# A change to a kernel

A Trainium2 kernel in raw Bass. Each change is traced through the code before it is run; then its result is given, and at the end why.

## The inputs

The reference program's inputs, by name, type and shape:

~~~text
x: float32 [1250, 768]
src: int32 [20000]
dst: int32 [20000]
edge_type_3: int32 [20000]
L0_gnn_W: float32 [768, 768]
L0_gnn_b: float32 [768]
L1_gnn_W1: float32 [3, 768, 768]
L1_gnn_q1: float32 [768, 4]
L1_gnn_k1: float32 [768, 4]
L1_gnn_b1: float32 [768]
L1_gnn_W2: float32 [3, 768, 768]
L1_gnn_q2: float32 [768, 1]
L1_gnn_k2: float32 [768, 1]
L1_gnn_b2: float32 [768]
~~~

## The kernel

This version passes the check below. Parts that the changes do not touch are left out, as marked.

~~~python
from contextlib import ExitStack
import concourse.bass as bass
from concourse import mybir
ALU = mybir.AluOpType
ACT = mybir.ActivationFunctionType
AX = mybir.AxisListType
F32 = mybir.dt.float32
BF16 = mybir.dt.bfloat16
F16 = mybir.dt.float16
I32 = mybir.dt.int32
ds = bass.ds
P = 128
N = 1250
E = 20000
D = 768
R = 3
NT = (N + P - 1) // P
NP_ = NT * P
KT = D // P
LAST = N - (NT - 1) * P
EP, EC = 125, 160
assert EP * EC == E
PAIR = 2 * P
MAXPAIRS = (E + NT * (PAIR - 1)) // PAIR
PAIRS_STEP = 3
NPAIR = R * NT * PAIRS_STEP
KB = 2 * PAIRS_STEP
SPREAD = 4
SPREAD_BANK = 2
MAX_AT = (1, 3, 5, 7, 8, 9)
MAX_STEPS = (R - 1) * len(MAX_AT)
SQ, SM = 32, 8
assert MAX_STEPS >= NT and len(MAX_AT) % 2 == 0
assert NPAIR >= MAXPAIRS + 2
T = 2 * NPAIR
HALF = D // 2
RING = 3
ROW = D + 4
ROUND = 12582912.0
NEG = -1.5e38
EPS_LN = 1e-5
EPS_Z = 1e-16
SLOPE = 0.2
def gnn_kernel(nc, x, src, dst, edge_type, W0, b0, W1, q1, k1, b1, W2, q2, k2, b2, out, debug=None):
    HEADS = {1: 4, 2: 1}
    Wd = {1: W1, 2: W2}
    qd = {1: q1, 2: q2}
    kd = {1: k1, 2: k2}
    bd = {0: b0, 1: b1, 2: b2}
    WIDTH = {0: D + 1, 1: D + HEADS[1], 2: D + HEADS[2]}
    rows = {l: nc.dram_tensor(f"rows{l}", [NP_ if l == 0 else R * NP_, WIDTH[l]], F32).ap() for l in (0, 1, 2)}
    keys = {l: nc.dram_tensor(f"keys{l}", [R * NP_, HEADS[l]], F32).ap() for l in (1, 2)}
    with ExitStack() as ctx:
        def sb(name, shape, dt=F32):
            return ctx.enter_context(nc.sbuf_tensor(name, shape, dt))
        def sem(name):
            return ctx.enter_context(nc.semaphore(name))
        ps = ctx.enter_context(nc.psum_tensor("ps", [P, 8, 512], F32))
# ... lines 59 to 61 left out
        wreg = sb("wreg", [P, 2, KT, D])
        hw0 = wreg[:, :, :, :].rearrange("p a k d -> p (a k d)")[:, 0:NT * D].rearrange("p (t d) -> p t d", t=NT)
        stT = sb("stT", [P, (T + 2 * (SPREAD - 1)) * P], BF16)
        ring = sb("ring", [P, 2 * RING, ROW])
        ringf = ring[:, :, :].rearrange("p a d -> p (a d)")
        w0s = ringf[:, 0:KT * D].rearrange("p (k d) -> p k d", k=KT)
        hn = sb("hn", [P, 2, D])
        stage = sb("stage", [P, 2, ROW])
        zw = sb("zw", [P, 2, 2, 4, P])
# ... lines 71 to 76 left out
        at = [0]
        def temp(words, dt=F32, parts=P):
            v = stf[0:parts, at[0]:at[0] + words]
            at[0] += words
            assert at[0] <= T * P // 2
            return v if dt == F32 else v.bitcast(dt)
# ... lines 83 to 85 left out
        dloc = temp(EC, F32, EP)
        t_a = temp(EC, F32, EP)
        t_b = temp(EC, F32, EP)
        field1 = temp(EC, F32, EP)
        field2 = temp(EC, F32, EP)
        slot_hi = temp(EC, F32, EP)
        slot_lo = temp(EC, F32, EP)
        bucket = temp(NT * EC // 2, BF16, EP).rearrange("p (j c) -> p j c", j=NT)
        cumA = temp(NT * EC // 2, BF16, EP).rearrange("p (j c) -> p j c", j=NT)
        cumB = temp(NT * EC // 2, BF16, EP).rearrange("p (j c) -> p j c", j=NT)
        wpos = temp(NT * EC, F32, EP).rearrange("p (j c) -> p j c", j=NT)
        upper = temp(P, F32, EP)
        ones = temp(P, F32, EP)
        rowtot = temp(NT, F32, EP)
        PB = 4
        oh_lo = temp(PB * P // 2, F16, EP).rearrange("p (b c) -> p b c", b=PB)
        oh_tg = temp(PB * P // 2, F16, EP).rearrange("p (b c) -> p b c", b=PB)
        oh_hi = temp(PB * T, F16, EP).rearrange("p (b f c) -> p b f c", b=PB, f=2)
        wt = [temp(D) for _ in range(2)]
        iota_f = sb("iota_f", [P, T])
        iota_h = sb("iota_h", [P, T], F16)
        iota_p = sb("iota_p", [P, 1])
        ident = sb("ident", [P, P])
        ident16 = sb("ident16", [P, P], BF16)
        zero16 = sb("zero16", [P, 512], BF16)
        half = sb("half", [P, NT])
        wqk = {l: sb(f"wqk{l}", [P, KT, 2, R * HEADS[l]]) for l in (1, 2)}
        qk = {l: sb(f"qk{l}", [P, KT, 2, HEADS[l]]) for l in (1, 2)}
        al = sb("al", [P, T * 4])
        fields = al[:, 0:2 * T].rearrange("p (f c) -> p f c", f=2)
        t_r = al[:, 2 * T:3 * T]
        t_s = al[:, 3 * T:4 * T]
        tl = sb("tl", [P, T])
        idx0 = sb("idx0", [P, T], I32)
# ... lines 120 to 146 left out
        rz = sb("rz", [P, 4])
        qe = ringf[:, 0:T * R * 4]
        s_x = [sem(f"s_x{i}") for i in range(4)]
        s_edges = sem("s_edges")
        s_w0 = sem("s_w0")
        s_qk = sem("s_qk")
        s_bias = [sem(f"s_bias{i}") for i in range(3)]
        wprep_in = [sem("wprep_in0"), sem("wprep_in1")]
        consts = sem("consts")
        pool_c = sem("pool_c")
        xpad = sem("xpad")
        t_ready, t_free = sem("t_ready"), sem("t_free")
        wt_used = sem("wt_used")
        wq_copied = sem("wq_copied")
        ranks_in, ranks_out = sem("ranks_in"), sem("ranks_out")
        bounds_ready = sem("bounds_ready")
        perm_in, perm_free = sem("perm_in"), sem("perm_free")
# ... lines 164 to 176 left out
        turn = sem("turn")
# ... lines 178 to 204 left out
        al_ready, e_ready = sem("al_ready"), sem("e_ready")
        elu_in, elu_exp = sem("elu_in"), sem("elu_exp")
        rows_go = {l: sem(f"rows_go{l}") for l in (1, 2)}
        o_ready = sem("o_ready")
        s_out = sem("s_out")
        s_dbg = sem("s_dbg")
        NW = 2 * R * KT
        tbank = [2 * (n % 2) for n in range(NW + NT)] + [4 + 2 * (n % 2) for n in range(2 * NT)]
        def tbuf(n):
            return psf[:, tbank[n] * 512:tbank[n] * 512 + D]
        def load_bounds(eng):
            eng.wait_ge(bounds_ready, 1)
            return [0] + [eng.value_load(bounds[0:1, j:j + 1], min_val=j, max_val=MAXPAIRS) for j in range(1, NT + 1)]
# ... lines 218 to 220 left out
        def _(sp):
            for a, v in enumerate((src, dst, edge_type)):
                sp.dma_start(e_i[:, a, :], v.rearrange("(p c) -> p c", p=EP)).then_inc(s_edges, 16)
            for n in range(3):
                sp.dma_start(xs[:, 3 * n:3 * n + 3, :],
                             x[3 * n * P:(3 * n + 3) * P, :].rearrange("(t p) d -> p t d", p=P)).then_inc(s_x[n], 16)
            sp.wait_ge(xpad, 1)
            sp.dma_start(xs[0:LAST, NT - 1, :], x[(NT - 1) * P:N, :]).then_inc(s_x[3], 16)
            for l in (1, 2):
                for a, v in enumerate((qd[l], kd[l])):
                    with nc.allow_non_contiguous_dma(reason="small vectors"):
                        sp.dma_start(qk[l][:, :, a, :], v.rearrange("(t p) h -> p t h", p=P)).then_inc(s_qk, 16)
            sp.dma_start(bias[:, :], bd[0].partition_broadcast(P)).then_inc(s_bias[0], 16)
            n = 0
            for l in (1, 2):
                for r in range(R):
                    if n >= 2:
                        sp.wait_ge(wt_used, (n - 1) * KT)
                    sp.dma_start(wreg[:, n % 2, :, :], Wd[l][r].rearrange("(k p) n -> p k n", p=P)).then_inc(wprep_in[n % 2], 16)
                    n += 1
                    if n == 2:
                        sp.dma_start(w0s, W0.rearrange("(k p) n -> p k n", p=P)).then_inc(s_w0, 16)
            for nt in range(NT):
                sp.wait_ge(hw_ready, 2 * nt + 2)
                sp.dma_start(rows[0][nt * P:(nt + 1) * P, 0:D], hw0[:, nt, :]).then_inc(s_rows0, 16)
            sp.wait_ge(dinv_ready, 1)
            with nc.allow_non_contiguous_dma(reason="one column"):
                sp.dma_start(rows[0].rearrange("(t p) d -> p t d", p=P)[:, :, D:D + 1], dinv[:, :].unsqueeze(2)).then_inc(s_rows0, 16)
            bnd = load_bounds(sp)
            groups = (bnd[NT] + (RING - 1)) // RING
            def relay(l):
                sp.sem_inc(g_in[l], 1)
                with sp.Fori(0, groups) as g:
                    for s in range(2 * RING):
                        sp.wait_ge(g_sem[l][s], 16 * (g + 1))
                        sp.sem_inc(g_in[l], 1)
            relay(0)
            def load_weights(l, r):
                sp.dma_start(wreg[:, r % 2, :, :], Wd[l][r].rearrange("(k p) n -> p k n", p=P)).then_inc(s_wb[l][r % 2], 16)
            sp.wait_ge(x1_ready, NT)
            sp.dma_start(bias[:, :], bd[1].partition_broadcast(P)).then_inc(s_bias[1], 16)
            for l in (1, 2):
                if l == 1:
# ... lines 264 to 269 left out
                for r in range(R):
                    with nc.allow_non_contiguous_dma(reason="rows of keys"):
                        sp.dma_start(keys[l][r * NP_:(r + 1) * NP_, :].rearrange("(t p) h -> p t h", p=P),
                                     kst[:, r, :, 0:HEADS[l]]).then_inc(s_keys, 16)
                for r in range(R):
                    for nt in range(NT):
# ... lines 276 to 282 left out
                        sp.wait_ge(stage_in[l], 4 + 2 * n + 2)
                        sp.dma_start(rows[l][r * NP_ + nt * P:r * NP_ + (nt + 1) * P, :], stage[:, nt % 2, 0:WIDTH[l]]).then_inc(stage_out[l][nt % 2], 16)
                if l == 1:
                    load_weights(2, 0)
                    load_weights(2, 1)
                relay(l)
                if l == 1:
                    sp.wait_ge(hn_ready, 3 * NT)
                    sp.dma_start(bias[:, :], bd[2].partition_broadcast(P)).then_inc(s_bias[2], 16)
            for j in range(NT):
                n = P if j < NT - 1 else LAST
# ... lines 294 to 302 left out
        def _(pool):
            nc.gpsimd.iota(iota_f[:, :], [[1, T]], base=0, channel_multiplier=0, allow_small_or_imprecise_dtypes=True).then_inc(pool_c, 1)
            nc.gpsimd.iota(iota_h[:, :], [[1, T]], base=0, channel_multiplier=0, allow_small_or_imprecise_dtypes=True).then_inc(pool_c, 1)
            nc.gpsimd.iota(iota_p[:, :], [[0, 1]], base=0, channel_multiplier=1, allow_small_or_imprecise_dtypes=True).then_inc(pool_c, 1)
            nc.gpsimd.memset(half[:, :], -0.5).then_inc(pool_c, 1)
            nc.gpsimd.memset(zero16[:, :], 0.0).then_inc(pool_c, 1)
            nc.gpsimd.memset(ones[:, :], 1.0).then_inc(pool_c, 1)
            nc.gpsimd.memset(idxr[:, T:T + KB], 0).then_inc(pool_c, 1)
            pool.wait_ge(pool_c, 7)
            pool.wait_ge(var_ready, 1)
            nc.gpsimd.tensor_tensor(rstd[:, :], vare[:, :], half[:, :], ALU.pow).then_inc(rstd_ready, 1)
            pool.wait_ge(deg_ready, 1)
            nc.gpsimd.tensor_tensor(dinv[:, :], deg[:, :], half[:, :], ALU.pow).then_inc(dinv_ready, 1)
            bnd = load_bounds(pool)
            groups = (bnd[NT] + (RING - 1)) // RING
            def gather_rows(l, idx, ix0):
                with pool.Fori(0, groups) as g:
                    pool.wait_ge(g_in[l], 2 * RING * g + 1)
                    nc.gpsimd.tensor_copy(idxs[:, :], idx[:, ds(g * (2 * RING), 2 * RING)]).then_inc(ix, 1)
                    pool.wait_ge(ix, g + (ix0 + 1))
                    pool.sem_inc(turn, 1)
                    for s in range(2 * RING):
                        if s % 2 == 0:
                            pool.wait_ge(w_used[l], g * (2 * RING) + (s + 2))
                            pool.sem_inc(turn, 1)
                        nc.gpsimd.indirect_dma_start(ring[:, s, 0:WIDTH[l]], None, rows[l], bass.IndirectOffsetOnAxis(idxs[:, s:s + 1], 0)).then_inc(g_sem[l][s], 16)
            pool.wait_ge(slots_ready, 1)
            pool.wait_ge(s_rows0, 16 * (NT + 1))
            gather_rows(0, idx0, 0)
            pool.wait_ge(var_ready, 2)
            nc.gpsimd.tensor_tensor(rstd[:, :], vare[:, :], half[:, :], ALU.pow).then_inc(rstd_ready, 1)
            ix_count = groups
            kix_count = 0
            for l in (1, 2):
                H = HEADS[l]
                batches2 = (bnd[NT] + (2 * PAIRS_STEP - 1)) // (2 * PAIRS_STEP)
                def ask_keys(hf, batch, n):
                    nc.gpsimd.tensor_copy(kidx[:, hf, :], idxr[:, ds(batch * KB, KB)]).then_inc(k_ix, 1)
                    pool.wait_ge(k_ix, n)
                    pool.sem_inc(turn, 1)
                    for s in range(KB):
                        nc.gpsimd.indirect_dma_start(kb[:, hf, s, 0:H], None, keys[l], bass.IndirectOffsetOnAxis(kidx[:, hf, s:s + 1], 0)).then_inc(k_in[l][hf], 16)
                def score(hf, g):
                    batch = 2 * g + hf
                    pool.wait_ge(k_in[l][hf], 16 * KB * g + 16 * KB)
                    nc.gpsimd.tensor_tensor(atmp[:, 0:KB * H].rearrange("p (c h) -> p c h", h=H), qs[:, ds(batch * (KB * H), KB * H)].rearrange("p (c h) -> p c h", h=H), kb[:, hf, :, 0:H], ALU.add).then_inc(k_used[l], 1)
                    pool.wait_ge(k_used[l], batch + 1)
                    nc.gpsimd.tensor_scalar(btmp[:, 0:KB * H], atmp[:, 0:KB * H], 0.0, SLOPE, ALU.min, ALU.mult).then_inc(b_used[l], 1)
                    nc.gpsimd.tensor_scalar(ctmp[:, 0:KB * H], atmp[:, 0:KB * H], 0.0, None, ALU.max).then_inc(b_used[l], 1)
                    pool.wait_ge(b_used[l], 2 * batch + 2)
                    nc.gpsimd.tensor_tensor(al[:, ds(batch * (KB * H), KB * H)], btmp[:, 0:KB * H], ctmp[:, 0:KB * H], ALU.add).then_inc(al_step[l], PAIRS_STEP)
                    pool.wait_ge(al_step[l], PAIRS_STEP * batch + PAIRS_STEP)
                pool.wait_ge(s_keys, 16 * R * l)
                ask_keys(0, 0, kix_count + 1)
                pool.wait_ge(qs_ready, l)
                with pool.Fori(0, batches2) as g:
                    ask_keys(1, 2 * g + 1, kix_count + (2 * g + 2))
                    score(0, g)
                    ask_keys(0, 2 * g + 2, kix_count + (2 * g + 3))
                    score(1, g)
                pool.wait_ge(k_in[l][0], 16 * KB * batches2 + 16 * KB)
                kix_count = kix_count + (2 * batches2 + 1)
                for hf in range(2):
                    pool.wait_ge(stage_out[l][hf], 16 * R * NT // 2)
                pool.wait_ge(rows_go[l], 1)
                gather_rows(l, idxr, ix_count)
                ix_count = ix_count + groups
        @block.scalar
        def _(act):
            def copy_t(n, out_ap, func=ACT.Copy):
                act.wait_ge(t_ready, n + 1)
                return nc.scalar.activation(out_ap, tbuf(n), func)
            for n in range(NW):
                if n >= 2:
                    act.wait_ge(wt_used, n - 1)
                copy_t(n, wt[n % 2]).then_inc(t_free, 1)
            for l in (1, 2):
                act.wait_ge(wt_used, l * R * KT)
                nc.scalar.activation(wqk[l][:, :, :, :],
                                     ps[:, 3 + l, 0:KT * 2 * R * HEADS[l]].rearrange("p (k a q) -> p k a q", k=KT, a=2), ACT.Copy).then_inc(wq_copied, 1)
            for nt in range(NT):
                n = NW + nt
                copy_t(n, hT[:, :, nt * P:(nt + 1) * P], ACT.Relu).then_inc(t_free, 1)
                if nt >= 1:
                    for h in range(2):
                        act.wait_ge(p_ready, 2 * (nt - 1) + h + 1)
                        nc.scalar.activation(hw0[:, nt - 1, h * HALF:(h + 1) * HALF], ps[:, 4 + h, 0:HALF], ACT.Copy).then_inc(hw_ready, 1)
            for h in range(2):
                act.wait_ge(p_ready, 2 * (NT - 1) + h + 1)
                nc.scalar.activation(hw0[:, NT - 1, h * HALF:(h + 1) * HALF], ps[:, 4 + h, 0:HALF], ACT.Copy).then_inc(hw_ready, 1)
            bnd = load_bounds(act)
            act.wait_ge(perm_in, EC)
            for k in range(2 * (SPREAD - 1)):
                nc.scalar.activation(stT[:, ds(bnd[NT] * PAIR + k * P, P)], zero16[:, 0:P], ACT.Copy).then_inc(st_tail, 1)
            with act.Fori(0, bnd[NT]) as i:
                act.wait_ge(st_ready, i + 2)
                nc.scalar.activation(stT[:, ds(i * PAIR, PAIR)], ps[:, ds(i % 2 + 6, 1), 0:P].bitcast(BF16), ACT.Copy).then_inc(st_copied, 1)
            for l in (1, 2):
                H = HEADS[l]
                if l == 1:
                    for nt in range(NT):
                        copy_t(NW + NT + nt, hT[:, :, nt * P:(nt + 1) * P], ACT.Relu).then_inc(t_free, 1)
                for r in range(R):
                    for nt in range(NT):
                        b = nt % 2
                        if r * NT + nt >= 2:
                            act.wait_ge(stage_out[l][b], r * (16 * NT // 2) + 16 * (nt // 2))
                        for h in range(2):
                            act.wait_ge(p_ready, r * (2 * NT) + (2 * NT * (1 + R * (l - 1)) + 2 * nt + h + 1))
                            if H == 4:
                                o = stage[:, b, h * 2 * (HALF // 2 + 1):(h + 1) * 2 * (HALF // 2 + 1)].rearrange("p (a c) -> p a c", a=2)[:, :, 0:HALF // 2]
                                i_ = ps[:, 2 * b + h, 0:HALF].rearrange("p (a c) -> p a c", a=2)
                            else:
                                o = stage[:, b, h * HALF:(h + 1) * HALF]
                                i_ = ps[:, 2 * b + h, 0:HALF]
                            nc.scalar.activation(o, i_, ACT.Copy).then_inc(stage_in[l], 1)
                act.wait_ge(al_ready, l)
                nc.scalar.activation(al[:, 0:T * H], me[:, 0:T * H], ACT.Exp).then_inc(e_ready, 1)
                if l == 1:
                    for j in range(NT):
                        act.wait_ge(elu_in, j + 1)
                        nc.scalar.activation(etmp[:, :], etmp[:, :], ACT.Exp).then_inc(elu_exp, 1)
                        if j >= 1:
                            copy_t(NW + 2 * NT + j - 1, hT[:, :, (j - 1) * P:j * P]).then_inc(t_free, 1)
                    copy_t(NW + 3 * NT - 1, hT[:, :, (NT - 1) * P:NT * P]).then_inc(t_free, 1)
        @block.vector
        def _(dve):
            chain = [0]
            def link(ins):
                chain[0] += 1
                ins.then_inc(dve_c, 1)
                dve.wait_ge(dve_c, chain[0])
            V = nc.vector
            V.memset(xs[96:P, NT - 1, :], 0.0).then_inc(xpad, 1)
            dve.wait_ge(pool_c, 7)
            V.tensor_scalar(ident[:, :], iota_f[:, 0:P], iota_p[:, 0:1], None, ALU.is_equal).then_inc(consts, 1)
            V.tensor_scalar(ident16[:, :], iota_f[:, 0:P], iota_p[:, 0:1], None, ALU.is_equal).then_inc(consts, 1)
            V.tensor_scalar(upper[:, :], iota_f[0:EP, 0:P], iota_p[0:EP, 0:1], None, ALU.is_gt).then_inc(consts, 1)
            V.memset(stage[:, :, :], 1.0).then_inc(consts, 1)
            dve.wait_ge(s_edges, 48)
            link(V.tensor_copy(e_f, e_i))
            link(V.tensor_scalar(t_a, e_f[:, 1, :], 1.0 / P, -(P / 2 - 0.5) / P, ALU.mult, ALU.add))
            link(V.tensor_scalar(t_b, t_a, ROUND, None, ALU.add))
            link(V.tensor_scalar(dtile, t_b, -ROUND, None, ALU.add))
            link(V.scalar_tensor_tensor(dloc, dtile, -float(P), e_f[:, 1, :], ALU.mult, ALU.add))
# ... lines 448 to 458 left out
            cum = a
            V.tensor_copy(rowtot, cum[:, :, EC - 1]).then_inc(ranks_in, 1)
            dve.wait_ge(ranks_out, 1)
            link(V.tensor_scalar(cnt[:, :], ps[:, 7, NT:2 * NT], 1.0 / PAIR, (PAIR / 2 - 0.5) / PAIR, ALU.mult, ALU.add))
            link(V.tensor_scalar(tot[:, :], cnt[:, :], ROUND, None, ALU.add))
# ... lines 464 to 475 left out
            link(V.tensor_tensor(wpos, wpos, bucket, ALU.mult))
            link(V.tensor_reduce(t_a, wpos.rearrange("p j c -> p c j"), AX.X, ALU.add))
            link(V.tensor_scalar(t_b, t_a, 1.0 / P, -(P / 2 - 0.5) / P, ALU.mult, ALU.add))
            link(V.tensor_scalar(t_b, t_b, ROUND, None, ALU.add))
            link(V.tensor_scalar(slot_hi, t_b, -ROUND, None, ALU.add))
            link(V.scalar_tensor_tensor(slot_lo, slot_hi, -float(P), t_a, ALU.mult, ALU.add))
            dve.wait_ge(ranks_out, 1)
            def moments(j):
                V.bn_stats(stats[:, 0, :], xs[:, j, 0:HALF])
                link(V.bn_stats(stats[:, 1, :], xs[:, j, HALF:D]))
                link(V.bn_aggr(mv[:, j, :], stats[:, :, :].rearrange("p a c -> p (a c)")))
            for j in range(NT):
                if j % 3 == 0:
                    dve.wait_ge(s_x[j // 3], 16)
                if j == NT - 1:
                    dve.wait_ge(xpad, 1)
                moments(j)
            V.tensor_scalar(vare[:, :], mv[:, :, 1], EPS_LN, None, ALU.add).then_inc(var_ready, 1)
            dve.wait_ge(rstd_ready, 1)
            def edge_columns(c0):
                for b in range(PB):
                    dve.wait_ge(perm_free, c0 + (b + 1))
                    V.tensor_scalar(oh_lo[:, b, :], iota_h[0:EP, 0:P], slot_lo[:, ds(c0 + b, 1)], None, ALU.is_equal)
                    V.tensor_scalar(oh_tg[:, b, :], iota_h[0:EP, 0:P], dloc[:, ds(c0 + b, 1)], None, ALU.is_equal)
                    V.tensor_scalar(oh_hi[:, b, 0, :], iota_h[0:EP, :], slot_hi[:, ds(c0 + b, 1)], field1[:, ds(c0 + b, 1)], ALU.is_equal, ALU.mult)
                    V.tensor_scalar(oh_hi[:, b, 1, :], iota_h[0:EP, :], slot_hi[:, ds(c0 + b, 1)], field2[:, ds(c0 + b, 1)], ALU.is_equal, ALU.mult).then_inc(perm_in, 1)
            for j in range(NT):
                if j >= 2:
                    dve.wait_ge(t_ready, NW + j - 1)
                V.tensor_scalar(hn[:, j % 2, :], xs[:, j, :], mv[:, j, 0:1], rstd[:, j:j + 1], ALU.subtract, ALU.mult).then_inc(hn_ready, 1)
                with dve.Fori(j * (EC // NT // PB), (j + 1) * (EC // NT // PB)) as c:
                    edge_columns(PB * c)
            dve.wait_ge(perm_free, EC + PB)
            V.tensor_scalar(deg[:, :], ps[:, 7, 0:NT], 1.0, None, ALU.add).then_inc(deg_ready, 1)
            link(V.tensor_copy(fields[:, :, :], ps[:, 6, 0:2 * T].rearrange("p (f c) -> p f c", f=2)))
            link(V.tensor_scalar(t_s[:, :], fields[:, 0, :], -1.0, 0.0, ALU.add, ALU.max))
            V.tensor_copy(idx0[:, :], t_s[:, :])
            link(V.tensor_scalar(t_r[:, :], fields[:, 1, :], 1.0 / P, -(P / 2 + 0.5) / P, ALU.mult, ALU.add))
# ... lines 514 to 525 left out
            def finish0(j):
                dve.wait_ge(w_used[0], 2 * bnd[j + 1] + 2 * RING)
                if j == 0:
                    dve.wait_ge(dinv_ready, 1)
                    dve.wait_ge(s_bias[0], 16)
                bk = 2 * (j % 2)
                link(V.scalar_tensor_tensor(etmp[:, :].rearrange("p (a c) -> p a c", a=2), hw0[:, j, :].rearrange("p (a c) -> p a c", a=2), dinv[:, j:j + 1], ps[:, bk:bk + 2, 0:HALF], ALU.mult, ALU.add))
                dve.sem_inc(acc_free[0], 1)
                link(V.scalar_tensor_tensor(xs[:, j, :], etmp[:, :], dinv[:, j:j + 1], xs[:, j, :], ALU.mult, ALU.add))
                V.tensor_tensor(xs[:, j, :], xs[:, j, :], bias[:, :], ALU.add).then_inc(x1_ready, 1)
                dve.wait_ge(x1_ready, j + 1)
                moments(j)
            for j in range(NT):
                with dve.Fori(bnd[j], bnd[j + 1]) as i:
                    for b in range(2):
                        t = 2 * i + b
                        if b == 0:
                            dve.wait_ge(st_ready, i + 1)
                        V.tensor_scalar(s16[:, b, :], iota_h[:, 0:P], tl[:, ds(t, 1)], None, ALU.is_equal).then_inc(o16_in, 1)
                        dve.wait_ge(g_in[0], t + 2)
                        dve.wait_ge(w_used[0], t + (2 * RING - 1))
                        V.tensor_scalar(zw[:, 0, b, 0, :], iota_f[:, 0:P], tl[:, ds(t, 1)], ring[:, ds((i % RING) * 2 + b, 1), D:D + 1].rearrange("p a c -> p (a c)"), ALU.is_equal, ALU.mult).then_inc(w_in[0], 1)
                if j >= 1:
                    finish0(j - 1)
            finish0(NT - 1)
            V.tensor_scalar(vare[:, :], mv[:, :, 1], EPS_LN, None, ALU.add).then_inc(var_ready, 1)
            def spread_banks(width, stride):
                per = 512 // stride
                for a in range(-(-NPAIR // per)):
                    n = min(per, NPAIR - a * per)
                    c = (SPREAD_BANK + a) * 512
                    v = psf[:, c:c + n * stride].rearrange("p (i x) -> p i x", x=stride)[:, :, 0:2 * width]
                    yield 2 * a * per, 2 * n, v
            for l in (1, 2):
                H = HEADS[l]
                if l == 1:
                    dve.wait_ge(rstd_ready, 2)
                    for j in range(NT):
                        dve.wait_ge(t_ready, NW + NT + j - 1)
                        V.tensor_scalar(hn[:, j % 2, :], xs[:, j, :], mv[:, j, 0:1], rstd[:, j:j + 1], ALU.subtract, ALU.mult).then_inc(hn_ready, 1)
                if l == 2:
                    dve.wait_ge(s_keys, 16 * R)
# ... lines 568 to 590 left out
                def maxima(j):
                    bk = 4 + 2 * (j % 2)
                    dve.wait_ge(z_done[l], j + 1)
                    V.tensor_reduce(mx[:, j, 0:H], psf[:, bk * 512:bk * 512 + 2 * H * P].rearrange("p (b h e) -> p h b e", b=2, h=H), AX.XY, ALU.max).then_inc(z_read[l], 1)
                def mask(i, b):
                    V.tensor_scalar(negm[:, ds(i % 2, 1), b, :].rearrange("p a c -> p (a c)"), iota_f[:, 0:P], tl[:, ds(2 * i + b, 1)], NEG, ALU.not_equal, ALU.mult).then_inc(nm_step[l], 1)
                dve.sem_inc(m_chain[l], 1)
                for b in range(2):
                    V.tensor_scalar(negm[:, 0, b, :], iota_f[:, 0:P], tl[:, b:b + 1], NEG, ALU.not_equal, ALU.mult).then_inc(nm_step[l], 1)
                for j in range(NT):
                    run = zw[:, j % 2, :, 0:H, :]
# ... lines 602 to 634 left out
                def finish(j):
# ... lines 636 to 639 left out
                    W = HALF // 2 + 1
                    if l == 1:
                        zs = ps[:, bk:bk + 2, 0:2 * W].rearrange("p a (b c) -> p a b c", b=2)[:, :, :, W - 1]
                        link(V.tensor_scalar(z[:, 0:4].rearrange("p (a b) -> p a b", a=2), zs, EPS_Z, None, ALU.add))
                        link(V.reciprocal(rz[:, :], z[:, :]))
                        dve.wait_ge(t_ready, NW + 2 * NT + j - 1)
                        for h in range(4):
                            o = slice(h * (D // 4), (h + 1) * (D // 4))
# ... lines 648 to 673 left out
        def _(pe):
            mm = nc.tensor.matmul
            def transposes(n, tile):
                for k in range(KT):
                    last = nc.tensor.transpose(tbuf(n)[:, k * P:(k + 1) * P], tile(k), ident[:, :])
                last.then_inc(t_ready, 1)
            pe.wait_ge(consts, 4)
            pe.wait_ge(s_qk, 64)
            tiles = [(l, r, k) for l in (1, 2) for r in range(R) for k in range(KT)]
            def wq_tile(n):
                l, r, k = tiles[n]
                H = HEADS[l]
                pe.wait_ge(t_free, n + 1)
                o = ps[:, 3 + l, 0:KT * 2 * R * H].rearrange("p (k a r h) -> p k a r h", k=KT, a=2, r=R)[:, k, :, r, :]
                for f in range(KT):
                    last = mm(o, wt[n % 2][:, f * P:(f + 1) * P], qk[l][:, f, :, :], start=(f == 0), stop=(f == KT - 1))
                last.then_inc(wt_used, 1)
            for n, (l, r, k) in enumerate(tiles):
                if n >= 2:
                    pe.wait_ge(t_free, n - 1)
                if k == 0:
                    pe.wait_ge(wprep_in[(n // KT) % 2], 16 * (n // KT // 2 + 1))
                transposes(n, lambda f: wreg[:, (n // KT) % 2, k, f * P:(f + 1) * P])
                if n >= 1:
                    wq_tile(n - 1)
            wq_tile(NW - 1)
            pe.wait_ge(ranks_in, 1)
            mm(ps[:, 7, 0:NT], upper[:, :], rowtot, start=True, stop=True)
            mm(ps[:, 7, NT:2 * NT], ones[:, :], rowtot, start=True, stop=True).then_inc(ranks_out, 1)
            pe.wait_ge(s_w0, 16)
            pe.wait_ge(wq_copied, 2)
            pe.sem_inc(perm_free, PB)
            for nt in range(NT):
                n = NW + nt
                pe.wait_ge(hn_ready, nt + 1)
                pe.wait_ge(t_free, n - 1)
                for k in range(KT):
                    last = nc.tensor.transpose(tbuf(n)[:, k * P:(k + 1) * P], hn[:, nt % 2, k * P:(k + 1) * P], ident[:, :])
                last.then_inc(t_ready, 1)
                if nt == 0:
                    pe.wait_ge(perm_in, 1)
                    mm(ps[:, 6, 0:2 * T], zero16[0:EP, 0:P], zero16[0:EP, 0:2 * T], start=True, stop=False, skip_group_check=True)
                    mm(ps[:, 7, 0:NT], zero16[0:EP, 0:P], zero16[0:EP, 0:NT], start=True, stop=False, skip_group_check=True)
                with pe.Fori(nt * (EC // NT // PB), (nt + 1) * (EC // NT // PB)) as g:
                    c = PB * g
                    for b in range(PB):
                        pe.wait_ge(perm_in, c + (b + 1))
                        mm(ps[:, 6, 0:2 * T], oh_lo[:, b, :], oh_hi[:, b, :, :].rearrange("p f c -> p (f c)"), start=False, stop=False, skip_group_check=True)
                        mm(ps[:, 7, 0:NT], oh_tg[:, b, :], bucket[:, :, ds(c + b, 1)].rearrange("p j c -> p (j c)"), start=False, stop=False, skip_group_check=True).then_inc(perm_free, 1)
                pe.wait_ge(t_free, n + 1)
                for h in range(2):
                    if nt >= 1:
                        pe.wait_ge(hw_ready, 2 * (nt - 1) + h + 1)
                    for k in range(KT):
                        last = mm(ps[:, 4 + h, 0:HALF], hT[:, k, nt * P:(nt + 1) * P], w0s[:, k, h * HALF:(h + 1) * HALF], start=(k == 0), stop=(k == KT - 1))
                    last.then_inc(p_ready, 1)
            bnd = load_bounds(pe)
            def open_acc(l, j):
                if j >= 2:
                    pe.wait_ge(acc_free[l], j - 1)
                for a in range(2):
                    mm(ps[:, 2 * (j % 2) + a, 0:HALF + 2], zero16[:, 0:P], zero16[:, 0:HALF + 2], start=True, stop=False, skip_group_check=True)
            def spread(parts, width, stride, done):
                first = SPREAD_BANK * 512
                for a in range(-(-NPAIR * stride // 512)):
                    mm(psf[:, first + a * 512:first + (a + 1) * 512], zero16[:, 0:P], zero16[:, 0:512], start=True, stop=True)
                for j in range(NT):
                    with pe.Fori(bnd[j], bnd[j + 1], SPREAD) as i:
                        for k in range(2 * SPREAD):
                            for part in range(3):
                                last = mm(psf[:, ds(i * stride + (first + k // 2 * stride + k % 2 * width), width)], stT[:, ds(i * PAIR + k * P, P)], parts[:, j, part, 0:width], start=(part == 0), stop=(part == 2))
                last.then_inc(done, 1)
# ... lines 746 to 761 left out
            for l in (1, 2):
                H = HEADS[l]
                if l == 1:
                    pe.wait_ge(st_copied, bnd[NT] + 2)
                    for nt in range(NT):
# ... lines 767 to 771 left out
                        last.then_inc(t_ready, 1)
                pe.wait_ge(t_free, NW + (l + 1) * NT)
                pe.wait_ge(acc_free[l - 1], NT)
                for nt in range(NT):
# ... lines 776 to 784 left out
                def project(r, nt):
                    for h in range(2):
                        pe.wait_ge(stage_in[l], r * (2 * NT) + (2 * nt + h + 1))
                        for k in range(KT):
                            o = ds(r % 2, 1)
                            last = mm(ps[:, 2 * (nt % 2) + h, 0:HALF], hT[:, k, nt * P:(nt + 1) * P], wreg[:, o, k, h * HALF:(h + 1) * HALF].rearrange("p o c -> p (o c)"), start=(k == 0), stop=(k == KT - 1))
                        last.then_inc(p_ready, 1)
# ... lines 792 to 813 left out
                for j in range(NT + 1):
                    if j < NT:
                        open_acc(l, j)
                        with pe.Fori(bnd[j], bnd[j + 1]) as i:
                            for b in range(2):
# ... lines 819 to 821 left out
                                W = HALF // 2 + 1
# ... lines 823 to 837 left out
_INS = ['x', 'src', 'dst', 'edge_type_3', 'L0_gnn_W', 'L0_gnn_b', 'L1_gnn_W1', 'L1_gnn_q1', 'L1_gnn_k1', 'L1_gnn_b1',
        'L1_gnn_W2', 'L1_gnn_q2', 'L1_gnn_k2', 'L1_gnn_b2']
def kernel(**inputs):
# ... lines 841 to 846 left out
    for name in _INS:
        a = _np.ascontiguousarray(inputs[name])
        arrays[f"in_{name}"] = a
        args.append(nc.dram_tensor(f"in_{name}", a.shape, _mybir.dt.from_np(a.dtype), kind="ExternalInput").ap())
    out = nc.dram_tensor("out_x", (N, D), F32, kind="ExternalOutput").ap()
# ... lines 852 to 855 left out
~~~

## The check

Each version is built for the chip and then run in the instruction-level simulator with its race detector on. The run must end, and the outputs must be finite and agree with the reference within bounds. A version can fail by a data race, a semaphore race, a deadlock, NaN or inf, wrong values, a read of memory that it has not written, or a refusal by the build. The simulator fills memory that was never written with NaN and refuses most reads of bytes that still belong to an earlier tile. The race detector takes semaphore waits and drains, with what follows from them, as order. Queue order serves between TensorE's matmuls and transposes, except in the row-tile case below; on another engine it does not order a compute instruction's write after an earlier compute instruction's read, whatever the distance. It also counts as data races, when nothing orders them, two engines on one PSUM bank and 32-partition quadrant, reads included; two matmuls from different row tiles of one tiling mode into one bank and quadrant; and two Pool instructions in which different Q7 cores both read or both write the same 16 partitions, the cores being counted from each operand's start partition. A wait on an engine's compute instruction covers its earlier compute instructions. Most reads of SBUF or PSUM bytes last written under another tensor's name are refused, padding included.

## Change 1, to the kernel above

~~~diff
--- before.py
+++ after.py
@@ -36,6 +36,8 @@
 HALF = D // 2
 RING = 3
 ROW = D + 4
+GROUPS_W = {3: 2, 7: 2, 11: 1, 14: 1}
+GROUPS_P = (2, 2, 2, 2, 1, 1, 1, 1, 1, 1)
 ROUND = 12582912.0
 NEG = -1.5e38
 EPS_LN = 1e-5
@@ -97,10 +99,11 @@
         upper = temp(P, F32, EP)
         ones = temp(P, F32, EP)
         rowtot = temp(NT, F32, EP)
-        PB = 4
+        PB = 8
         oh_lo = temp(PB * P // 2, F16, EP).rearrange("p (b c) -> p b c", b=PB)
         oh_tg = temp(PB * P // 2, F16, EP).rearrange("p (b c) -> p b c", b=PB)
         oh_hi = temp(PB * T, F16, EP).rearrange("p (b f c) -> p b f c", b=PB, f=2)
+        dcol = temp(PB, F32, EP)
         wt = [temp(D) for _ in range(2)]
         iota_f = sb("iota_f", [P, T])
         iota_h = sb("iota_h", [P, T], F16)
@@ -110,7 +113,8 @@
         zero16 = sb("zero16", [P, 512], BF16)
         half = sb("half", [P, NT])
         wqk = {l: sb(f"wqk{l}", [P, KT, 2, R * HEADS[l]]) for l in (1, 2)}
-        qk = {l: sb(f"qk{l}", [P, KT, 2, HEADS[l]]) for l in (1, 2)}
+        qk1 = sb("qk1", [P, KT, 2, HEADS[1]])
+        qkb = zw[:, :, :, :, :].rearrange("p a b h c -> p (a b h c)")[:, 0:2 * D].rearrange("p (a d) -> p a d", a=2)
         al = sb("al", [P, T * 4])
         fields = al[:, 0:2 * T].rearrange("p (f c) -> p f c", f=2)
         t_r = al[:, 2 * T:3 * T]
@@ -150,6 +154,12 @@
         s_edges = sem("s_edges")
         s_w0 = sem("s_w0")
         s_qk = sem("s_qk")
+        s_qkb = sem("s_qkb")
+        wq2_done = sem("wq2_done")
+        ttr = sem("ttr")
+        tg_in = sem("tg_in")
+        dcol_in = sem("dcol_in")
+        slots_f = sem("slots_f")
         s_bias = [sem(f"s_bias{i}") for i in range(3)]
         wprep_in = [sem("wprep_in0"), sem("wprep_in1")]
         consts = sem("consts")
@@ -208,7 +218,7 @@
         o_ready = sem("o_ready")
         s_out = sem("s_out")
         s_dbg = sem("s_dbg")
-        NW = 2 * R * KT
+        NW = R * KT
         tbank = [2 * (n % 2) for n in range(NW + NT)] + [4 + 2 * (n % 2) for n in range(2 * NT)]
         def tbuf(n):
             return psf[:, tbank[n] * 512:tbank[n] * 512 + D]
@@ -226,20 +236,24 @@
                              x[3 * n * P:(3 * n + 3) * P, :].rearrange("(t p) d -> p t d", p=P)).then_inc(s_x[n], 16)
             sp.wait_ge(xpad, 1)
             sp.dma_start(xs[0:LAST, NT - 1, :], x[(NT - 1) * P:N, :]).then_inc(s_x[3], 16)
-            for l in (1, 2):
-                for a, v in enumerate((qd[l], kd[l])):
-                    with nc.allow_non_contiguous_dma(reason="small vectors"):
-                        sp.dma_start(qk[l][:, :, a, :], v.rearrange("(t p) h -> p t h", p=P)).then_inc(s_qk, 16)
+            for a, v in enumerate((qd[1], kd[1])):
+                with nc.allow_non_contiguous_dma(reason="small vectors"):
+                    sp.dma_start(qk1[:, :, a, :], v.rearrange("(t p) h -> p t h", p=P)).then_inc(s_qk, 16)
+            def prepare_load(l, r, buf):
+                sp.dma_start(wreg[:, buf, :, :], Wd[l][r].rearrange("(k p) n -> p k n", p=P)).then_inc(wprep_in[buf], 16)
+            prepare_load(1, 0, 0)
+            prepare_load(1, 1, 1)
+            for a, v in enumerate((qd[2], kd[2])):
+                sp.dma_start(qkb[:, a, :], v.rearrange("d o -> (d o)").partition_broadcast(P)).then_inc(s_qkb, 16)
             sp.dma_start(bias[:, :], bd[0].partition_broadcast(P)).then_inc(s_bias[0], 16)
-            n = 0
-            for l in (1, 2):
-                for r in range(R):
-                    if n >= 2:
-                        sp.wait_ge(wt_used, (n - 1) * KT)
-                    sp.dma_start(wreg[:, n % 2, :, :], Wd[l][r].rearrange("(k p) n -> p k n", p=P)).then_inc(wprep_in[n % 2], 16)
-                    n += 1
-                    if n == 2:
-                        sp.dma_start(w0s, W0.rearrange("(k p) n -> p k n", p=P)).then_inc(s_w0, 16)
+            sp.wait_ge(wt_used, KT)
+            prepare_load(1, 2, 0)
+            sp.dma_start(w0s, W0.rearrange("(k p) n -> p k n", p=P)).then_inc(s_w0, 16)
+            sp.wait_ge(wt_used, 2 * KT)
+            prepare_load(2, 0, 1)
+            for r in (1, 2):
+                sp.wait_ge(wq2_done, r)
+                prepare_load(2, r, 1)
             for nt in range(NT):
                 sp.wait_ge(hw_ready, 2 * nt + 2)
                 sp.dma_start(rows[0][nt * P:(nt + 1) * P, 0:D], hw0[:, nt, :]).then_inc(s_rows0, 16)
@@ -311,6 +325,17 @@
             pool.wait_ge(pool_c, 7)
             pool.wait_ge(var_ready, 1)
             nc.gpsimd.tensor_tensor(rstd[:, :], vare[:, :], half[:, :], ALU.pow).then_inc(rstd_ready, 1)
+            pool.wait_ge(slots_f, 1)
+            pool.sem_inc(tg_in, 1)
+            with pool.Fori(0, EC // PB) as g:
+                pool.wait_ge(tg_in, g * PB + 1)
+                nc.gpsimd.tensor_copy(dcol[:, :], dloc[:, ds(g * PB, PB)]).then_inc(dcol_in, 1)
+                pool.wait_ge(dcol_in, g + 1)
+                pool.sem_inc(turn, 1)
+                for b in range(PB):
+                    pool.wait_ge(perm_free, g * PB + (b + 1))
+                    pool.sem_inc(turn, 1)
+                    nc.gpsimd.tensor_scalar(oh_tg[:, b, :], iota_h[0:EP, 0:P], dcol[:, b:b + 1], None, ALU.is_equal).then_inc(tg_in, 1)
             pool.wait_ge(deg_ready, 1)
             nc.gpsimd.tensor_tensor(dinv[:, :], deg[:, :], half[:, :], ALU.pow).then_inc(dinv_ready, 1)
             bnd = load_bounds(pool)
@@ -347,6 +372,7 @@
                     pool.wait_ge(k_in[l][hf], 16 * KB * g + 16 * KB)
                     nc.gpsimd.tensor_tensor(atmp[:, 0:KB * H].rearrange("p (c h) -> p c h", h=H), qs[:, ds(batch * (KB * H), KB * H)].rearrange("p (c h) -> p c h", h=H), kb[:, hf, :, 0:H], ALU.add).then_inc(k_used[l], 1)
                     pool.wait_ge(k_used[l], batch + 1)
+                    pool.sem_inc(turn, 1)
                     nc.gpsimd.tensor_scalar(btmp[:, 0:KB * H], atmp[:, 0:KB * H], 0.0, SLOPE, ALU.min, ALU.mult).then_inc(b_used[l], 1)
                     nc.gpsimd.tensor_scalar(ctmp[:, 0:KB * H], atmp[:, 0:KB * H], 0.0, None, ALU.max).then_inc(b_used[l], 1)
                     pool.wait_ge(b_used[l], 2 * batch + 2)
@@ -361,6 +387,7 @@
                     ask_keys(0, 2 * g + 2, kix_count + (2 * g + 3))
                     score(1, g)
                 pool.wait_ge(k_in[l][0], 16 * KB * batches2 + 16 * KB)
+                pool.sem_inc(turn, 1)
                 kix_count = kix_count + (2 * batches2 + 1)
                 for hf in range(2):
                     pool.wait_ge(stage_out[l][hf], 16 * R * NT // 2)
@@ -376,10 +403,8 @@
                 if n >= 2:
                     act.wait_ge(wt_used, n - 1)
                 copy_t(n, wt[n % 2]).then_inc(t_free, 1)
-            for l in (1, 2):
-                act.wait_ge(wt_used, l * R * KT)
-                nc.scalar.activation(wqk[l][:, :, :, :],
-                                     ps[:, 3 + l, 0:KT * 2 * R * HEADS[l]].rearrange("p (k a q) -> p k a q", k=KT, a=2), ACT.Copy).then_inc(wq_copied, 1)
+            act.wait_ge(wt_used, NW)
+            nc.scalar.activation(wqk[1][:, :, :, :], ps[:, 4, 0:KT * 2 * R * HEADS[1]].rearrange("p (k a q) -> p k a q", k=KT, a=2), ACT.Copy).then_inc(wq_copied, 1)
             for nt in range(NT):
                 n = NW + nt
                 copy_t(n, hT[:, :, nt * P:(nt + 1) * P], ACT.Relu).then_inc(t_free, 1)
@@ -438,7 +463,6 @@
             V.tensor_scalar(ident[:, :], iota_f[:, 0:P], iota_p[:, 0:1], None, ALU.is_equal).then_inc(consts, 1)
             V.tensor_scalar(ident16[:, :], iota_f[:, 0:P], iota_p[:, 0:1], None, ALU.is_equal).then_inc(consts, 1)
             V.tensor_scalar(upper[:, :], iota_f[0:EP, 0:P], iota_p[0:EP, 0:1], None, ALU.is_gt).then_inc(consts, 1)
-            V.memset(stage[:, :, :], 1.0).then_inc(consts, 1)
             dve.wait_ge(s_edges, 48)
             link(V.tensor_copy(e_f, e_i))
             link(V.tensor_scalar(t_a, e_f[:, 1, :], 1.0 / P, -(P / 2 - 0.5) / P, ALU.mult, ALU.add))
@@ -479,7 +503,7 @@
             link(V.tensor_scalar(t_b, t_b, ROUND, None, ALU.add))
             link(V.tensor_scalar(slot_hi, t_b, -ROUND, None, ALU.add))
             link(V.scalar_tensor_tensor(slot_lo, slot_hi, -float(P), t_a, ALU.mult, ALU.add))
-            dve.wait_ge(ranks_out, 1)
+            dve.sem_inc(slots_f, 1)
             def moments(j):
                 V.bn_stats(stats[:, 0, :], xs[:, j, 0:HALF])
                 link(V.bn_stats(stats[:, 1, :], xs[:, j, HALF:D]))
@@ -492,19 +516,37 @@
                 moments(j)
             V.tensor_scalar(vare[:, :], mv[:, :, 1], EPS_LN, None, ALU.add).then_inc(var_ready, 1)
             dve.wait_ge(rstd_ready, 1)
-            def edge_columns(c0):
-                for b in range(PB):
-                    dve.wait_ge(perm_free, c0 + (b + 1))
-                    V.tensor_scalar(oh_lo[:, b, :], iota_h[0:EP, 0:P], slot_lo[:, ds(c0 + b, 1)], None, ALU.is_equal)
-                    V.tensor_scalar(oh_tg[:, b, :], iota_h[0:EP, 0:P], dloc[:, ds(c0 + b, 1)], None, ALU.is_equal)
-                    V.tensor_scalar(oh_hi[:, b, 0, :], iota_h[0:EP, :], slot_hi[:, ds(c0 + b, 1)], field1[:, ds(c0 + b, 1)], ALU.is_equal, ALU.mult)
-                    V.tensor_scalar(oh_hi[:, b, 1, :], iota_h[0:EP, :], slot_hi[:, ds(c0 + b, 1)], field2[:, ds(c0 + b, 1)], ALU.is_equal, ALU.mult).then_inc(perm_in, 1)
+            def edge_groups(first, count):
+                with dve.Fori(first, first + count) as g:
+                    for b in range(PB):
+                        c = ds(g * PB + b, 1)
+                        dve.wait_ge(perm_free, g * PB + (b + 1))
+                        V.tensor_scalar(oh_lo[:, b, :], iota_h[0:EP, 0:P], slot_lo[:, c], None, ALU.is_equal)
+                        V.tensor_scalar(oh_hi[:, b, 0, :], iota_h[0:EP, :], slot_hi[:, c], field1[:, c], ALU.is_equal, ALU.mult)
+                        V.tensor_scalar(oh_hi[:, b, 1, :], iota_h[0:EP, :], slot_hi[:, c], field2[:, c], ALU.is_equal, ALU.mult).then_inc(perm_in, 1)
+            def prepare(r):
+                dve.wait_ge(wprep_in[1], 16 * (2 + r))
+                if r == 0:
+                    dve.wait_ge(s_qkb, 32)
+                for k in range(KT):
+                    for a in range(2):
+                        n = (r * KT + k) * 2 + a
+                        if n >= 2:
+                            dve.wait_ge(ttr, n - 1)
+                        V.tensor_tensor_reduce(stage[:, a, 0:D], wreg[:, 1, k, :], qkb[:, a, :], 1.0, 0.0, ALU.mult, ALU.add, wqk[2][:, k, a, r:r + 1]).then_inc(ttr, 1)
+                dve.wait_ge(ttr, 2 * KT * (r + 1))
+                dve.sem_inc(wq2_done, 1)
+            sorted_ = sum(GROUPS_W.values())
+            edge_groups(0, sorted_)
             for j in range(NT):
                 if j >= 2:
                     dve.wait_ge(t_ready, NW + j - 1)
                 V.tensor_scalar(hn[:, j % 2, :], xs[:, j, :], mv[:, j, 0:1], rstd[:, j:j + 1], ALU.subtract, ALU.mult).then_inc(hn_ready, 1)
-                with dve.Fori(j * (EC // NT // PB), (j + 1) * (EC // NT // PB)) as c:
-                    edge_columns(PB * c)
+                edge_groups(sorted_, GROUPS_P[j])
+                sorted_ += GROUPS_P[j]
+                if j < R:
+                    prepare(j)
+            V.memset(stage[:, :, :], 1.0)
             dve.wait_ge(perm_free, EC + PB)
             V.tensor_scalar(deg[:, :], ps[:, 7, 0:NT], 1.0, None, ALU.add).then_inc(deg_ready, 1)
             link(V.tensor_copy(fields[:, :, :], ps[:, 6, 0:2 * T].rearrange("p (f c) -> p f c", f=2)))
@@ -677,32 +719,48 @@
                 for k in range(KT):
                     last = nc.tensor.transpose(tbuf(n)[:, k * P:(k + 1) * P], tile(k), ident[:, :])
                 last.then_inc(t_ready, 1)
-            pe.wait_ge(consts, 4)
-            pe.wait_ge(s_qk, 64)
-            tiles = [(l, r, k) for l in (1, 2) for r in range(R) for k in range(KT)]
+            pe.wait_ge(consts, 3)
+            pe.wait_ge(s_qk, 32)
             def wq_tile(n):
-                l, r, k = tiles[n]
-                H = HEADS[l]
+                r, k = n // KT, n % KT
+                H = HEADS[1]
                 pe.wait_ge(t_free, n + 1)
-                o = ps[:, 3 + l, 0:KT * 2 * R * H].rearrange("p (k a r h) -> p k a r h", k=KT, a=2, r=R)[:, k, :, r, :]
+                o = ps[:, 4, 0:KT * 2 * R * H].rearrange("p (k a r h) -> p k a r h", k=KT, a=2, r=R)[:, k, :, r, :]
                 for f in range(KT):
-                    last = mm(o, wt[n % 2][:, f * P:(f + 1) * P], qk[l][:, f, :, :], start=(f == 0), stop=(f == KT - 1))
+                    last = mm(o, wt[n % 2][:, f * P:(f + 1) * P], qk1[:, f, :, :], start=(f == 0), stop=(f == KT - 1))
                 last.then_inc(wt_used, 1)
-            for n, (l, r, k) in enumerate(tiles):
+            def sort_group(g):
+                c = PB * g
+                if g == 0:
+                    pe.wait_ge(perm_in, 1)
+                    mm(ps[:, 6, 0:2 * T], zero16[0:EP, 0:P], zero16[0:EP, 0:2 * T], start=True, stop=False, skip_group_check=True)
+                    mm(ps[:, 7, 0:NT], zero16[0:EP, 0:P], zero16[0:EP, 0:NT], start=True, stop=False, skip_group_check=True)
+                for b in range(PB):
+                    pe.wait_ge(perm_in, c + b + 1)
+                    mm(ps[:, 6, 0:2 * T], oh_lo[:, b, :], oh_hi[:, b, :, :].rearrange("p f c -> p (f c)"), start=False, stop=False, skip_group_check=True)
+                    pe.wait_ge(tg_in, c + b + 2)
+                    mm(ps[:, 7, 0:NT], oh_tg[:, b, :], bucket[:, :, c + b], start=False, stop=False, skip_group_check=True).then_inc(perm_free, 1)
+            sorted_ = 0
+            for n in range(NW):
+                r, k = n // KT, n % KT
                 if n >= 2:
                     pe.wait_ge(t_free, n - 1)
                 if k == 0:
-                    pe.wait_ge(wprep_in[(n // KT) % 2], 16 * (n // KT // 2 + 1))
-                transposes(n, lambda f: wreg[:, (n // KT) % 2, k, f * P:(f + 1) * P])
+                    pe.wait_ge(wprep_in[r % 2], 16 * (r // 2 + 1))
+                transposes(n, lambda f: wreg[:, r % 2, k, f * P:(f + 1) * P])
                 if n >= 1:
                     wq_tile(n - 1)
+                if n == 1:
+                    pe.wait_ge(ranks_in, 1)
+                    mm(ps[:, 7, 0:NT], upper[:, :], rowtot, start=True, stop=True)
+                    mm(ps[:, 7, NT:2 * NT], ones[:, :], rowtot, start=True, stop=True).then_inc(ranks_out, 1)
+                    pe.sem_inc(perm_free, PB)
+                for g in range(GROUPS_W.get(n, 0)):
+                    sort_group(sorted_)
+                    sorted_ += 1
             wq_tile(NW - 1)
-            pe.wait_ge(ranks_in, 1)
-            mm(ps[:, 7, 0:NT], upper[:, :], rowtot, start=True, stop=True)
-            mm(ps[:, 7, NT:2 * NT], ones[:, :], rowtot, start=True, stop=True).then_inc(ranks_out, 1)
             pe.wait_ge(s_w0, 16)
-            pe.wait_ge(wq_copied, 2)
-            pe.sem_inc(perm_free, PB)
+            pe.wait_ge(wq_copied, 1)
             for nt in range(NT):
                 n = NW + nt
                 pe.wait_ge(hn_ready, nt + 1)
@@ -710,16 +768,9 @@
                 for k in range(KT):
                     last = nc.tensor.transpose(tbuf(n)[:, k * P:(k + 1) * P], hn[:, nt % 2, k * P:(k + 1) * P], ident[:, :])
                 last.then_inc(t_ready, 1)
-                if nt == 0:
-                    pe.wait_ge(perm_in, 1)
-                    mm(ps[:, 6, 0:2 * T], zero16[0:EP, 0:P], zero16[0:EP, 0:2 * T], start=True, stop=False, skip_group_check=True)
-                    mm(ps[:, 7, 0:NT], zero16[0:EP, 0:P], zero16[0:EP, 0:NT], start=True, stop=False, skip_group_check=True)
-                with pe.Fori(nt * (EC // NT // PB), (nt + 1) * (EC // NT // PB)) as g:
-                    c = PB * g
-                    for b in range(PB):
-                        pe.wait_ge(perm_in, c + (b + 1))
-                        mm(ps[:, 6, 0:2 * T], oh_lo[:, b, :], oh_hi[:, b, :, :].rearrange("p f c -> p (f c)"), start=False, stop=False, skip_group_check=True)
-                        mm(ps[:, 7, 0:NT], oh_tg[:, b, :], bucket[:, :, ds(c + b, 1)].rearrange("p j c -> p (j c)"), start=False, stop=False, skip_group_check=True).then_inc(perm_free, 1)
+                for g in range(GROUPS_P[nt]):
+                    sort_group(sorted_)
+                    sorted_ += 1
                 pe.wait_ge(t_free, n + 1)
                 for h in range(2):
                     if nt >= 1:
@@ -727,6 +778,7 @@
                     for k in range(KT):
                         last = mm(ps[:, 4 + h, 0:HALF], hT[:, k, nt * P:(nt + 1) * P], w0s[:, k, h * HALF:(h + 1) * HALF], start=(k == 0), stop=(k == KT - 1))
                     last.then_inc(p_ready, 1)
+            assert sorted_ * PB == EC
             bnd = load_bounds(pe)
             def open_acc(l, j):
                 if j >= 2:
~~~

### Trace

**Step 1. The hunks, in order.**
- `GROUPS_W`, `GROUPS_P`: a static schedule of sorting groups over PE's weight tiles and node tiles.
- `PB` 4→8 and new `dcol`: enlarges the temporaries inside `stT`.
- `qk` becomes `qk1`; `qkb` is a view of `zw`.
- Six new semaphores: `s_qkb`, `wq2_done`, `ttr`, `tg_in`, `dcol_in`, `slots_f`.
- `NW` 36→18, which shifts all `t_ready`/`t_free` counts and `tbank`.
- SP: new order of weight loads into `wreg`, with layer 2 weights only in buffer 1.
- Pool: builds `oh_tg` in a loop; extra `turn` increments.
- Act: one `wqk` copy, from bank 4.
- DVE: `stage` memset moved; `edge_groups`, `prepare`.
- PE: waits 4→3 and 64→32; ranks matmuls at `n == 1`; `sort_group` in banks 6 and 7.

**Step 2. Schedule count.** `GROUPS_W` gives 2+2+1+1 = 6. `GROUPS_P` gives 8+6 = 14. 20 groups × 8 = 160 = `EC`, so `assert sorted_ * PB == EC` holds. Pool's `Fori(0, EC // PB)` also runs 20 trips, and DVE runs 6+14.

**Step 3. Space in `stT`.** T = 180, so the limit is 11520 words. The printed temporaries are 7×160 = 1120, three of 800, `wpos` 1600, 266 for `upper`/`ones`/`rowtot`, 512+512+1440 for the one-hots, `dcol` 8, `wt` 1536: 9394 words. Lines 83 to 85 are left out; `e_i`, `e_f` and `dtile` used on 125 rows need 480+480+160 = 1120 if each is a temporary. That makes 10514, under 11520 by 1006 words, about 4 KiB, and the sum is exact under that reading.

Does the longer area now meet Act's tail write at `bnd[NT] * PAIR`? The smallest `bnd[NT]` is 79, giving bf16 column 20224, word 10112. The area above that word is `wt[1]` (9746 to 10514). Its readers are the `wq_tile` matmuls, and Act itself waits `wt_used, NW` before the tail, so an overlap is ordered. The one-hots and `dcol` end at 8978, below it.

**Step 4. `perm_free` for columns 0, 8, 159.** PE adds 8 at `n == 1`, then 1 per `oh_tg` matmul. Writing column c waits c+1. Column 0 needs 1, given by the 8. Column 8 needs 9, so matmul 0 is finished and slot 0 is free. Column 159 needs 160, so matmul 151 is finished, the same slot 7. DVE and Pool both use this rule. The `oh_lo` matmul precedes the incrementing one on the same queue, so both buffers are covered. The final wait `EC + PB` = 168 equals 8+160.

**Step 5. `tg_in` and `dcol`.** Pool first adds 1; after column c the count is c+2, which is what PE waits for with `c + b + 2`. The loop head at g = 1 waits 9, so all eight readers of `dcol` have finished before it is rewritten; at g = 19 it waits 153 = 1+152. The copy is followed by `dcol_in, g + 1`, which closes Pool's read-after-write, a wait the Trainium skill's GPSIMD page asks for where cores differ. All operands start at partition 0, so cores own the same rows each time. All operands are in SBUF. `dloc` and `iota_h` are written: `slots_f` is raised after the `link` of `slot_lo`, whose wait covers `dloc`, and Pool waited `pool_c, 7`.

**Step 6. Can `sort_group` deadlock inside the weight loop?** At n = 3 PE needs columns 0 to 15. DVE reaches `edge_groups(0, 6)` after ranks, moments and `rstd_ready`. Ranks need PE only at n = 1, and Pool makes `rstd` before its new loop. Columns 8 to 15 need matmuls 0 to 7, which run in that same n = 3. Groups 2 and 3 come at 7, 4 at 11, 5 at 14.

Then DVE writes `hn` 0 and columns 48 to 63. Column 56 needs matmul 48, in group 6, which PE issues after the transposes of nt = 0; these need `hn_ready, 1`, already raised. PE's `s_w0` follows `wt_used, 6`, and `wq_copied, 1` follows the 18 tiles. Next comes `prepare(0)`, needing `wprep_in[1]` at 32, from SP after `wt_used, 12`, already passed. SP waits for `wq2_done` 1 and 2, raised by `prepare(0)` and `prepare(1)`. No cycle forms: `hn` 1 merely waits for `prepare(0)`.

**Step 7. Weight buffers.** Semaphore `wprep_in[0]` counts W1[0] 16 and W1[2] 32; `wprep_in[1]` counts W1[1] 16 and W2 32, 48, 64. PE waits 16, 16, 32, and DVE waits `16 * (2 + r)` = 32, 48, 64: agreement. W1[2] overwrites buffer 0 after six tiles, W2[0] buffer 1 after twelve. Later overwrites of buffer 1 follow `wait_ge(ttr, 12 * (r + 1))`.

`hw0` covers 7680 words of `wreg`, and buffer 1 starts at 4608, so tile 6 and later overlap it. Does Act write `hw0[:, 6]` while DVE still reads? Its `p_ready` needs `hn` 6, which DVE issues after `prepare(2)` at j = 2, whose last wait is 36. Tiles 0 to 5 overlap only buffer 0, read by PE transposes that finish before `wt_used` 18, and Act waits for that.

**Step 8. `prepare` arithmetic and aliases.** `wqk[2][p, k, a, r]` must be the sum over n of W[k·128+p, n]·q[n]. `wreg[:, 1, k, :]` holds that row and `qkb` the vector on every partition, so the sum matches the removed transposed matmul. `stage[:, a]` is rewritten at n after `ttr, n - 1`, which covers instruction n−2. Both inputs start at partition 0, avoiding the quadrant trouble. `qkb` needs 1536 of `zw`'s 2048 words; it lies under the name `zw` and is filled before the reads by `s_qkb, 32`. DVE's first `zw` writes come after `ttr` 36. The argument order of `tensor_tensor_reduce` cannot be confirmed from the text.

**Step 9. The moved memset.** `V.memset(stage[:, :, :], 1.0)` carries no increment. It follows the `ttr` 36 wait, so it does not race the scratch writes. Next on DVE comes `deg_ready`, an increment on a later instruction that covers it; Act's `stage` writes come after many DVE-driven waits, such as `x1_ready`-driven `hn` and `p_ready` of layer 1. Without the memset `consts` reaches 3, as PE waits. The columns of ones are restored before SP sends them.

**Step 10. PSUM.** Transposes use banks 0 to 3, `wq_tile` bank 4, sorting 6 and 7. DVE's reads of ranks in bank 7 are linked before `slot_lo`, and PE clears bank 7 only after `perm_in, 1`, so there is no collision there. The dropped second `ranks_out` wait repeated an earlier one. A `start` in bank 4 clears bits of bank 4 only, so sums in 6 and 7 survive interleaving. `tbank` alternates properly; bank 4 is read by Act before projection via `wq_copied, 1`.

**Step 11. Weighing.** No printed line yields a fault. Hidden lines naming `qk` or `consts` and the builder's view of `tensor_tensor_reduce` remain unknown. The riskiest new access is Act's `hw0` writes over buffer 1, closed by `dve.wait_ge(ttr, 2 * KT * (r + 1))` ahead of `hn` 6. A pass is the forecast, with a data race or a build refusal next.

Verdict before the run: it passes the check (chance of passing: 77 in 100).

### Result

The version passed the check.

## Why change 1 passed

A near version failed with a data race:

~~~text
RaceCondition: Single-core race (core 0)
WRITE(stT) without proper synchronization with prior op READ(stT) which is Pool instruction #17, but this WRITE is only synchronized with Pool instructions through #16.
Prior Instruction I-485 :  PL TensorScalarPtr out=[dt.float16@stT_set+14164:[[23808, 125], [1, 128]]] in=[dt.float16@iota_h_set:[[180, 125], [1, 128]], dt.float32@stT_set+8971:[[11904, 125], [1, 1]]] op0=AluOpType.is_equal reverse0=False op1=AluOpType.bypass reverse1=False apply_transpose=False is_tensor_scalar_addr=False is_scalar_tensor_tensor=False is_tensor_tensor_scan=False negate_second_output=False  update:S[tg_in]++1
[cut]
~~~

From that version to this one:

~~~diff
--- before.py
+++ after.py
@@ -327,13 +327,13 @@
             nc.gpsimd.tensor_tensor(rstd[:, :], vare[:, :], half[:, :], ALU.pow).then_inc(rstd_ready, 1)
             pool.wait_ge(slots_f, 1)
+            pool.sem_inc(tg_in, 1)
             with pool.Fori(0, EC // PB) as g:
-                pool.wait_ge(perm_free, g * PB + 1)
+                pool.wait_ge(tg_in, g * PB + 1)
                 nc.gpsimd.tensor_copy(dcol[:, :], dloc[:, ds(g * PB, PB)]).then_inc(dcol_in, 1)
                 pool.wait_ge(dcol_in, g + 1)
                 pool.sem_inc(turn, 1)
                 for b in range(PB):
-                    if b:
-                        pool.wait_ge(perm_free, g * PB + (b + 1))
-                        pool.sem_inc(turn, 1)
+                    pool.wait_ge(perm_free, g * PB + (b + 1))
+                    pool.sem_inc(turn, 1)
                     nc.gpsimd.tensor_scalar(oh_tg[:, b, :], iota_h[0:EP, 0:P], dcol[:, b:b + 1], None, ALU.is_equal).then_inc(tg_in, 1)
             pool.wait_ge(deg_ready, 1)
@@ -739,5 +739,5 @@
                     pe.wait_ge(perm_in, c + b + 1)
                     mm(ps[:, 6, 0:2 * T], oh_lo[:, b, :], oh_hi[:, b, :, :].rearrange("p f c -> p (f c)"), start=False, stop=False, skip_group_check=True)
-                    pe.wait_ge(tg_in, c + b + 1)
+                    pe.wait_ge(tg_in, c + b + 2)
                     mm(ps[:, 7, 0:NT], oh_tg[:, b, :], bucket[:, :, c + b], start=False, stop=False, skip_group_check=True).then_inc(perm_free, 1)
             sorted_ = 0
~~~

The easiest place to break is `dcol`, one eight-column buffer that Pool rewrites in every group. The rewrite must follow Pool's own eight reads of the previous group. The line that ensures this is `pool.wait_ge(tg_in, g * PB + 1)`. With the initial `pool.sem_inc(tg_in, 1)`, the value 9 at g = 1 means that all eight `tensor_scalar` instructions have completed.

The near version waited `perm_free, g * PB + 1` instead. At g = 1 that is 9, which is PE's 8 plus matmul 0. Matmul 0 had waited only for `tg_in` 1, so column 0 alone is covered. The message agrees: the unordered read is at `stT_set+8971`, and the sizes put `dcol` at 8970, so it is column b = 1. Its output at 14164 is likewise slot 1 of `oh_tg`, whose base is 14036. Pool is covered through #16, and the read is #17. The writer is cut off; it is likely the `tensor_copy` into `dcol`.

PE's `c + b + 2` absorbs the extra increment. The deciding rule is the check's: queue order on Pool does not order a write after an earlier read.

On a chip. No chip run of this version is shown, and a pass in the simulator leaves that open.

The trace in hindsight. The forecast was right. Step 5 decided it: it counts `tg_in` to 9 at g = 1 and 153 at g = 19, so every reader of `dcol` has finished before the copy. Step 11 ranked Act's `hw0` writes as the riskiest new access, while the near run broke at `dcol`, which step 5 had closed. Step 3 guessed 1120 words for left-out lines; the message's offset 8971 fits that sum, with `dcol` at 8970 to 8977. The pass settles, for the build and the simulator, the doubts about the `tensor_tensor_reduce` arguments and about unseen uses of `qk` and `consts`. Steps 9 and 10 leaned partly on left-out lines.

To carry over. When a Pool loop refills a small operand buffer, check that the wait before the refill counts completion of all the earlier readers, not a consumer's count that proves only the first. If a semaphore gets an initial increment, recheck every other wait on it.
